# A change to a kernel

A Trainium2 kernel in raw Bass. Each change is traced through the code before it is run; then its result is given, and at the end why.

## The inputs

From the reference program:

~~~python
kernel_name = 'mk_audio_tower_d1_tok_audfeat768_r4_ad7947'
~~~

The reference program's inputs, by name, type and shape:

~~~text
x: float32 [32, 375, 192]
L0_tok_gamma: float32 [192]
L0_tok_beta: float32 [192]
L0_tok_w: float32 [192]
L0_tok_b: float32 [1]
L0_attn_w_qkv: float32 [192, 576]
L0_attn_b_qkv: float32 [576]
L0_attn_w_l: float32 [12, 12]
L0_attn_b_l: float32 [12]
L0_attn_w_w: float32 [12, 12]
L0_attn_b_w: float32 [12]
L0_attn_w_proj: float32 [192, 192]
L0_attn_b_proj: float32 [192]
L0_ffn_router_w: float32 [8, 192]
L0_ffn_Wg: float32 [8, 768, 192]
L0_ffn_Wu: float32 [8, 768, 192]
L0_ffn_Wd: float32 [8, 192, 768]
~~~

## The kernel

This version passes the check below. Parts that the changes do not touch are left out, as marked.

~~~python
import concourse.bass as bass
from concourse import mybir
from contextlib import ExitStack
F32 = mybir.dt.float32
F32R = mybir.dt.float32r
U32 = mybir.dt.uint32
I32 = mybir.dt.int32
ALU = mybir.AluOpType
ACT = mybir.ActivationFunctionType
AX = mybir.AxisListType
B, N, C = 32, 375, 192
KEEP = int(N * 0.7)
H, D = 12, 16
# ... lines 14 to 21 left out
TILE = 88
# ... lines 23 to 41 left out
QUAD = 4
QUADS = H // QUAD
# ... lines 44 to 53 left out
LATE = {"bqk": 4, "wl": 2 * H, "blr": H, "mix": ROWS, "wp": QUADS * C, "bp": C, "rw": 2 * E}
# ... lines 55 to 58 left out
T = B * KEEP
# ... lines 60 to 62 left out
SLOTS = -(-(E * REGION + (TILES + 2) * 128) // 128 ** 2) * 128 ** 2
# ... lines 64 to 67 left out
def build(nc, x, tok, early_w, late_w, WgT, WuT, WdT, out, xs, who, n_rows):
    outer = ExitStack()
    with outer:
        outer.enter_context(nc.allow_non_contiguous_dma(reason="biases and slot numbers"))
        def sem(name):
            return outer.enter_context(nc.semaphore(name))
        def alloc(ctx, name, shape, dt=F32, side=None):
            return ctx.enter_context(nc.sbuf_tensor(name, shape, dt, side=side))
# ... lines 76 to 102 left out
        att = ExitStack()
# ... lines 104 to 118 left out
        nobody = alloc(att, "nobody", [128, 128, 2], U32)
# ... lines 120 to 129 left out
        score = alloc(att, "score", [NP, X_RING, TPP])
        sve = alloc(att, "sve", [NP, TPP])
        sra = alloc(att, "sra", [NP, TPP])
        srb = alloc(att, "srb", [NP, TPP])
        earlier = alloc(att, "earlier", [NP, TPP, N])
        row0 = alloc(att, "row0", [NP, B])
        sc_wide = alloc(att, "sc_wide", [NP, TPP, NP])
        above = alloc(att, "above", [NP, TPP])
        equal = alloc(att, "equal", [NP, TPP])
        place = alloc(att, "place", [NP, X_RING, TPP], U32)
        late = alloc(att, "late", [128, sum(LATE.values())], side="right")
        bqk = late[:, columns(LATE, "bqk")]
        wl = late[:, columns(LATE, "wl")].rearrange("p (j h) -> p j h", j=2)
        blr = late[:, columns(LATE, "blr")]
        mix = late[:, columns(LATE, "mix")]
        wp = late[:, columns(LATE, "wp")].rearrange("p (k c) -> p k c", k=QUADS)
        bp = late[0:TILE, columns(LATE, "bp")]
        rw = late[0:CH, columns(LATE, "rw")].rearrange("p (j e) -> p j e", j=2)
        half = alloc(att, "half", [128, 3], side="right")
        idc = alloc(att, "idc", [TILE, 3], side="right")
        nmax = alloc(att, "nmax", [128, RT], side="right")
        zsum = alloc(att, "zsum", [128, RT], side="right")
        rz = alloc(att, "rz", [128, RT], side="right")
        oT = alloc(att, "oT", [128, QUADS, KEEP], side="right")
        x_res = alloc(att, "x_res", [TILE, 3, C], side="right")
        hres = alloc(att, "hres", [TILE, 3, C], side="right")
        n2 = alloc(att, "n2", [TILE, 3, C], side="right")
        n2T = alloc(att, "n2T", [CH, 2, KEEP], side="right")
        st2 = alloc(att, "st2", [TILE, 3, 6], side="right")
        mv2 = alloc(att, "mv2", [TILE, 3, 2], side="right")
        ve = alloc(att, "ve", [TILE, 3], side="right")
        ra = alloc(att, "ra", [TILE, 3], side="right")
        rb = alloc(att, "rb", [TILE, 3], side="right")
        lg = alloc(att, "lg", [TILE, 3, E], side="right")
        mx = alloc(att, "mx", [TILE, 3, 8], side="right")
        ix = alloc(att, "ix", [TILE, 3, 8], U32, side="right")
        ixf = alloc(att, "ixf", [TILE, 3, 2], side="right")
        oh = alloc(att, "oh", [TILE, 2, 3, E], side="right")
        ohs = alloc(att, "ohs", [TILE, 3, E], side="right")
        dl = alloc(att, "dl", [TILE, 3], side="right")
        ed = alloc(att, "ed", [TILE, 3], side="right")
        ed1 = alloc(att, "ed1", [TILE, 3], side="right")
# ... lines 172 to 179 stand in the diff
        wg, wu = wgu[:, 0, :], wgu[:, 1, :]
        wd = alloc(ffn, "wd", [128, E * (F // 128) * C])
        hh = alloc(ffn, "hh", [128, 2, F])
        who_all = alloc(ffn, "who_all", [128, TILES * 2], U32)
        from_row = alloc(ffn, "from_row", [128, 2], U32)
        to_row = alloc(ffn, "to_row", [128, 2], U32)
        xg = alloc(ffn, "xg", [128, 2, DUP])
        x_hi = alloc(ffn, "x_hi", [128, 2, 2, 128], F32R)
        x_lo = alloc(ffn, "x_lo", [128, 2, 2, 128], F32R)
        sg = alloc(ffn, "sg", [128, F])
        hT = alloc(ffn, "hT", [128, F // 128, 128])
        yo = alloc(ffn, "yo", [128, 2, C])
        w3 = [w.rearrange("p (j e f) -> p j e f", j=3, e=E) for w in (wg, wu)]
        raw3 = [w.bitcast(F32) for w in w3]
        ffn.close()
        dve_passed, pool_passed = sem("dve_passed"), sem("pool_passed")
        pool_c = sem("pool_c")
        consts_ready = sem("consts_ready")
        x_loaded = [sem(f"x_loaded{i}") for i in range(X_RING)]
        tok_loaded = sem("tok_loaded")
        dve_prep, dve_stat, dve_rank, pool_sel = sem("dve_prep"), sem("dve_stat"), sem("dve_rank"), sem("pool_sel")
        dots_ready, score_ready = sem("dots_ready"), sem("score_ready")
        wide_ready, rows_ready, place_ready = sem("wide_ready"), sem("rows_ready"), sem("place_ready")
        scattered = [sem(f"scattered{i}") for i in range(X_RING)]
        w_loaded = sem("w_loaded")
        prep_ready = sem("prep_ready")
        x_in_loaded = sem("x_in_loaded")
        x_res_loaded, x_res_ready = sem("x_res_loaded"), sem("x_res_ready")
        hn_ready, hnT_psum, hnT_ready = sem("hn_ready"), sem("hnT_psum"), sem("hnT_ready")
        q_psum, qs_ready, k_psum, kT_ready = sem("q_psum"), sem("qs_ready"), sem("k_psum"), sem("kT_ready")
        v_psum, v_ready = sem("v_psum"), sem("v_ready")
        qh_hi, qh_lo = sem("qh_hi"), sem("qh_lo")
        bq_ready, q_full_ready = sem("bq_ready"), sem("q_full_ready")
        bl_hi, bl_ready = sem("bl_hi"), sem("bl_ready")
        w_hi_ready, w_lo_ready, hnT_hi, kT_hi = sem("w_hi_ready"), sem("w_lo_ready"), sem("hnT_hi"), sem("kT_hi")
        kT_again = sem("kT_again")
        s_psum, max_done = sem("s_psum"), sem("max_done")
        exp_done, rz_ready, wz_ready = sem("exp_done"), sem("rz_ready"), sem("wz_ready")
        t_psum, p_ready = sem("t_psum"), sem("p_ready")
        u_psum, oT_ready = sem("u_psum"), sem("oT_ready")
        proj_psum, hres_ready, n2_ready = sem("proj_psum"), sem("hres_ready"), sem("n2_ready")
        ve_ready, pool_norm = sem("ve_ready"), sem("pool_norm")
# ... lines 222 to 228 stand in the diff
        h_stored, n_stored = sem("h_stored"), sem("n_stored")
        att_over = sem("att_over")
        wd_loaded = sem("wd_loaded")
        raw_loaded = [[sem(f"{name}_loaded{e}") for e in range(E)] for name in ("gate", "up")]
        first_hi, rest_hi = sem("first_hi"), sem("rest_hi")
        first_split, rest_split = sem("first_split"), sem("rest_split")
        tab_cols, tab_psum = sem("tab_cols"), sem("tab_psum")
        x_hi_ready = sem("x_hi_ready")
        tab_ready = sem("tab_ready")
        dve_tab = sem("dve_tab")
        who_loaded = [sem(f"who_loaded{i}") for i in range(2)]
        index_ready = sem("index_ready")
        added = sem("added")
        xg_loaded = [sem(f"xg_loaded{i}") for i in range(2)]
        xgT_psum, x_lo_ready = sem("xgT_psum"), sem("x_lo_ready")
        gu_psum, silu_done, hh_ready = sem("gu_psum"), sem("silu_done"), sem("hh_ready")
        hT_psum, hT_ready, y_psum, y_ready = sem("hT_psum"), sem("hT_ready"), sem("y_psum"), sem("y_ready")
        block = outer.enter_context(nc.Block())
        class Chain:
            def __init__(self, eng, signal, per):
                self.eng, self.sem, self.per, self.n, self.base = eng, signal, per, 0, 0
            def start(self, n):
                self.base, self.n = n * self.per, 0
            def mark(self, ins):
                self.n += 1
                ins.then_inc(self.sem, 1)
            def sync(self, apart=None):
                if apart is not None:
                    wait_apart(self.eng, self.sem, self.base + self.n, apart)
                else:
                    self.eng.wait_ge(self.sem, self.base + self.n)
            def link(self, ins):
                self.mark(ins)
                self.sync()
            def end(self):
                assert self.n == self.per, (self.n, self.per)
        def wait_apart(eng, signal, value, passed):
            eng.wait_ge(signal, value)
            eng.sem_inc(passed, 1)
        def wait(eng, signal, value):
            if not isinstance(value, int) or value > 0:
                eng.wait_ge(signal, value)
        def batches(eng, body, between={}):
            for b in range(B):
                body(b, b % 2, b > 0, True, b < B - 1)
            body(B, B % 2, True, False, False, between)
        def batches_ahead(eng, body, between=None):
            for b in range(B):
                body(b, b % 2, b > 0, True, b < B - 1, b < B - 2)
            if between is not None:
                between()
            body(B, B % 2, True, False, False, False)
        def w_blocks(j):
            pairs = []
            for i in range(2):
                pairs.append((lambda w, c=i * DUP: w[:, c:c + CA], w_raw[:, j, i * C:i * C + CA]))
                pairs.append((lambda w, c=i * DUP + CA: w[:, c:c + 2 * CB].rearrange("p (a q) -> p a q", a=2),
                              w_raw[:, j, i * C + CA:i * C + C].unsqueeze(1).to_broadcast([128, 2, CB])))
            pairs.append((lambda w: w[:, 2 * DUP:2 * DUP + C], w_raw[:, j, 2 * C:3 * C]))
            return pairs
        def tok_rows(b, t):
# ... lines 290 to 296 stand in the diff
            if r >= lag:
                return [(b, r - lag)] if this else []
            return [(b - 1, r - lag + RT)] if prev else []
        SCORES, TURNED, VALUES = (0, 1, 5), (2, 3), 4
        def score_bank(r):
# ... lines 302 to 308 stand in the diff
        def halves(b, r, step, nxt, this, prev):
            own = [(b, g, j) for (g, j), at in HALF_SLOTS.items() if at[step] == r + RT and this and prev]
# ... lines 311 to 318 stand in the diff
        def _(sp):
            sp.sem_inc(h_stored, 32)
            sp.sem_inc(n_stored, 64)
            xv = x.rearrange("b (p t) c -> p b t c", t=TPP)
            def load_rows(s):
                sp.dma_start(xr[:, s % X_RING, :, 0:C], xv[:, s]).then_inc(x_loaded[s % X_RING], 16)
            load_rows(0)
            sp.dma_start(tokp[:], tok).then_inc(tok_loaded, 16)
            sp.wait_ge(x_loaded[0], 16)
            load_rows(1)
            sp.dma_start(early[:], early_w).then_inc(w_loaded, 16)
            load_rows(2)
            sp.dma_start(late[:], late_w).then_inc(w_loaded, 16)
            def load_x(b):
                sp.dma_start(x_in[:, 0:2, :], xs[bass.ds(b * N, 2 * TILE), :].rearrange("(t p) w -> p t w", p=TILE)).then_inc(x_in_loaded, 16)
                sp.dma_start(x_in[0:SIZES[2], 2, :], xs[bass.ds(b * N + 2 * TILE, SIZES[2]), :]).then_inc(x_in_loaded, 16)
            def load_res(b):
                sp.dma_start(x_res[:, 0:2, :], xs[bass.ds(b * N, 2 * TILE), 0:C].rearrange("(t p) w -> p t w", p=TILE)).then_inc(x_res_loaded, 16)
                sp.dma_start(x_res[0:SIZES[2], 2, :], xs[bass.ds(b * N + 2 * TILE, SIZES[2]), 0:C]).then_inc(x_res_loaded, 16)
            def store(b):
                sp.wait_ge(hres_ready, b + 1)
                sp.dma_start(out[bass.ds(b * KEEP, 2 * TILE), :].rearrange("(t p) w -> p t w", p=TILE), hres[:, 0:2, :]).then_inc(h_stored, 16)
                sp.dma_start(out[tok_rows(b, 2), :], hres[0:SIZES[2], 2, :]).then_inc(h_stored, 16)
                sp.wait_ge(n2_ready, b + 1)
                for c, src in ((slice(0, C), slice(0, C)), (slice(C, DUP), slice(CA, C))):
                    sp.dma_start(n_rows[bass.ds(b * KEEP, 2 * TILE), c].rearrange("(t p) w -> p t w", p=TILE), n2[:, 0:2, src]).then_inc(n_stored, 16)
                    sp.dma_start(n_rows[tok_rows(b, 2), c], n2[0:SIZES[2], 2, src]).then_inc(n_stored, 16)
            def chosen(s):
                sp.wait_ge(scattered[s % X_RING], 16 * TPP * (s // X_RING + 1))
            chosen(0)
            load_x(0)
            load_rows(X_RING)
            chosen(1)
            sp.wait_ge(hn_ready, 1)
            load_x(1)
            load_rows(X_RING + 1)
            sp.wait_ge(blank_ready, 1)
            for k in range(BLANKS):
                sp.dma_start(who.rearrange("(k p n) o -> k p n o", p=128, n=128)[k], nobody[:]).then_inc(ids_zeroed, 16)
            sp.dma_start(n_rows[T:T + 128, :], blank[:]).then_inc(ids_zeroed, 16)
            sp.dma_start(out[T:T + 128, :], blank[:, 0:C]).then_inc(ids_zeroed, 16)
            def body(b, odd, prev, this, nxt, nxt2):
                if nxt2:
                    chosen(b + 2)
                    sp.wait_ge(hn_ready, b + 2)
                    load_x(b + 2)
                if b + 2 + X_RING < B:
                    load_rows(b + 2 + X_RING)
                if prev:
                    store(b - 1)
                if this:
                    load_res(b)
            def load_weights(experts):
                for e in experts:
                    for k in range(2):
                        src = (WgT, WuT)[k][:, e * 2 * F:(e + 1) * 2 * F].rearrange("p (j f) -> p j f", j=2)
                        sp.dma_start(raw3[k][:, 1:3, e, :], src).then_inc(raw_loaded[k][e], 16)
            def heads_over():
                sp.wait_ge(u_psum, 2 * QUADS * B)
                sp.wait_ge(ids_zeroed, 16 * (BLANKS + 2))
                load_weights(range(0, E // 2))
            batches_ahead(sp, body, heads_over)
            load_weights(range(E // 2, E))
            sp.dma_start(wd[:], WdT).then_inc(wd_loaded, 16)
            sp.wait_ge(att_over, 4)
# ... lines 384 to 390 stand in the diff
                    sp.wait_ge(who_loaded[s], 16 * n)
                sp.dma_start(who_all[:, bass.ds(2 * i, 2)], who[bass.ds(at, 128), :]).then_inc(who_loaded[s], 16)
            for s in range(2):
                load_who(s, s, 0)
            with sp.Fori(1, TILES // 2) as n:
                for s in range(2):
                    load_who(2 * n + s, s, n)
            sp.wait_ge(added, 16 * TILES)
        @block.gpsimd
        def _(pool):
            ch = Chain(pool, pool_c, 0)
            ch.link(pool.memset(ident[:], 0.0))
            ch.link(pool.affine_select(out=ident[:], in_=ident[:], compare_op=ALU.not_equal, fill=1.0, base=0,
                                       pattern=[[-1, 128]], channel_multiplier=1))
            ch.link(pool.memset(half[:], -0.5))
            ch.link(pool.memset(earlier[:], 1.0))
            for t in range(TPP):
                ch.link(pool.affine_select(out=earlier[:, t, :].rearrange("p (a q) -> p a q", a=TPP),
                                           in_=earlier[:, t, :].rearrange("p (a q) -> p a q", a=TPP),
                                           compare_op=ALU.is_gt, fill=0.0, base=t,
                                           pattern=[[-1, TPP], [-TPP, NP]], channel_multiplier=TPP))
            ch.link(pool.iota(row0[:], pattern=[[N, B]], base=0, channel_multiplier=0,
                              allow_small_or_imprecise_dtypes=True))
            pool.sem_inc(consts_ready, 1)
            sel_c = Chain(pool, pool_sel, 8)
            def sel_score(s):
                c = sel_c
                c.start(s)
                rstd = xr[:, s % X_RING, :, C + 1]
                wait_apart(pool, dots_ready, s + 1, pool_passed)
                c.link(pool.tensor_scalar(sve[:], rstd, EPS, None, ALU.add))
                c.link(pool.tensor_tensor(sra[:], sve[:], half[0:NP, :], ALU.pow))
                c.link(pool.tensor_tensor(srb[:], sra[:], sra[:], ALU.mult))
                c.mark(pool.tensor_tensor(srb[:], srb[:], sve[:], ALU.mult))
                c.sync(pool_passed)
                c.link(pool.tensor_scalar(srb[:], srb[:], -0.5, 0.5, ALU.mult, ALU.add))
                c.link(pool.tensor_tensor(srb[:], srb[:], sra[:], ALU.mult))
                c.link(pool.tensor_tensor(rstd, srb[:], sra[:], ALU.add))
                c.mark(pool.tensor_tensor(score[:, s % X_RING], dots[:, s % X_RING], rstd, ALU.mult))
                c.sync(pool_passed)
                pool.tensor_scalar(score[:, s % X_RING], score[:, s % X_RING], c0[:, 0:1], None, ALU.add).then_inc(score_ready, 1)
                pool.wait_ge(score_ready, s + 1)
                c.end()
            def scatter(s):
                wait_apart(pool, place_ready, s + 1, pool_passed)
                for t in range(TPP):
                    pool.indirect_dma_start(out=xs, out_offset=bass.IndirectOffsetOnAxis(ap=place[:, s % X_RING, t:t + 1], axis=0),
                                            in_=xr[:, s % X_RING, t, :], in_offset=None).then_inc(scattered[s % X_RING], 16)
# ... lines 439 to 447 left out
            def route_consts():
# ... lines 449 to 461 left out
                ch.link(pool.iota(idc[:], pattern=[[TILE, 3]], base=0, channel_multiplier=1,
# ... lines 463 to 482 left out
            def q_scaled(b, g):
                k = b * NG + g
                wait(pool, qh_lo, 2 * (k - Q_RING + 1))
                n = tiles_of(g)
                for j in range(2):
                    pool.tensor_tensor(q_full[:, k % Q_RING, j, 0:n * ROWS].rearrange("p (r h q) -> p r h q", r=n, h=H),
                                       qs[:, j, GT * QT * g:GT * QT * g + QT * n].rearrange("p (r q) -> p r q", r=n).unsqueeze(2).to_broadcast([128, n, H, QT]),
                                       wl[:, j, :].unsqueeze(1).unsqueeze(3).to_broadcast([128, n, H, QT]),
                                       ALU.mult).then_inc(q_full_ready, 1)
                pool.wait_ge(q_full_ready, 2 * k + 2)
            def k_again(b, odd):
                wait_apart(pool, kT_hi, b + 1, pool_passed)
                par = odd * 4 * KEEP
                pool.tensor_copy(kT[0:CB, par + 3 * KEEP:par + 4 * KEEP], kT[0:CB, par + 2 * KEEP:par + 3 * KEEP]).then_inc(kT_again, 1)
                pool.wait_ge(kT_again, b + 1)
            def residual(b):
                pool.wait_ge(x_res_loaded, 32 * b + 32)
                for t in range(3):
                    n = SIZES[t]
                    ins = pool.tensor_tensor(x_res[0:n, t, :], x_res[0:n, t, :], bp[0:n, :], ALU.add)
                ins.then_inc(x_res_ready, 1)
                pool.wait_ge(x_res_ready, b + 1)
            def normalize(b):
                c = norm_c
                c.start(b)
                wait_apart(pool, ve_ready, b + 1, pool_passed)
                c.link(pool.tensor_scalar(ve[:], mv2[:, :, 1], EPS, None, ALU.add))
                c.link(pool.tensor_tensor(ra[:], ve[:], half[0:TILE, :], ALU.pow))
                c.link(pool.tensor_tensor(rb[:], ra[:], ra[:], ALU.mult))
                c.mark(pool.tensor_tensor(rb[:], rb[:], ve[:], ALU.mult))
                c.sync(pool_passed)
                c.link(pool.tensor_scalar(rb[:], rb[:], -0.5, 0.5, ALU.mult, ALU.add))
                c.link(pool.tensor_tensor(rb[:], rb[:], ra[:], ALU.mult))
                c.link(pool.tensor_tensor(rb[:], rb[:], ra[:], ALU.add))
                wait(pool, n2T_psum, b)
                wait_apart(pool, n_stored, 64 * b + 64, pool_passed)
                for t in range(3):
                    ins = pool.tensor_scalar(n2[:, t, :], hres[:, t, :], mv2[:, t, 0:1], rb[:, t:t + 1], ALU.subtract, ALU.mult)
                ins.then_inc(n2_ready, 1)
                pool.wait_ge(n2_ready, b + 1)
                c.end()
            def send_ids(b, first, count):
                wait_apart(pool, slots_ready, b + 1, pool_passed)
# ... lines 526 to 533 stand in the diff
                if sent:
                    pool.wait_ge(slots_ready, b - 1)
                if prev and this:
                    q_scaled(b, 3)
                if prev:
                    residual(b - 1)
                if sent:
                    send_ids(b - 2, 0, 2)
                if nxt:
                    pool.wait_ge(qs_ready, b + 2)
                    q_scaled(b + 1, 0)
                if b + AHEAD < B:
                    sel_score(b + AHEAD)
                if nxt:
                    k_again(b + 1, 1 - odd)
                    q_scaled(b + 1, 1)
                if prev:
                    normalize(b - 1)
                if nxt:
                    q_scaled(b + 1, 2)
                if b + AHEAD < B:
                    scatter(b + AHEAD)
                if sent:
                    send_ids(b - 2, 2, 4)
                if b == 1:
                    pool.wait_ge(ids_zeroed, 16 * (BLANKS + 2))
            pool.wait_ge(w_loaded, 32)
            pool.wait_ge(qs_ready, 1)
            q_scaled(0, 0)
            k_again(0, 0)
            q_scaled(0, 1)
            scatter(2)
            for g in range(2, NG):
                q_scaled(0, g)
            route_consts()
# ... lines 569 to 575 stand in the diff
                pool.wait_ge(who_loaded[s], 16 * n + 16)
                wait(pool, xgT_psum, i - 1)
                pool.tensor_copy(from_row[:, s:s + 1], who_all[:, bass.ds(2 * i, 1)]).then_inc(index_ready, 1)
            def gather_go(i, s, n):
                pool.indirect_dma_start(out=xg[:, s, :], out_offset=None, in_=n_rows,
                                        in_offset=bass.IndirectOffsetOnAxis(ap=from_row[:, s:s + 1], axis=0)).then_inc(xg_loaded[s], 16)
            def add(i, s):
                wait(pool, added, 16 * i)
                pool.tensor_copy(to_row[:, s:s + 1], who_all[:, bass.ds(2 * i, 1)]).then_inc(index_ready, 1)
            def add_go(i, s):
                pool.indirect_dma_start(out=out, out_offset=bass.IndirectOffsetOnAxis(ap=to_row[:, s:s + 1], axis=0),
                                        in_=yo[:, s, :], in_offset=None, compute_op=ALU.add).then_inc(added, 16)
            def step(i, s, n):
                gather(i, s, n)
                wait_apart(pool, index_ready, 2 * i - 2, pool_passed)
                gather_go(i, s, n)
                add(i - 3, 1 - s)
                pool.wait_ge(index_ready, 2 * i - 1)
                wait_apart(pool, y_ready, i - 2, pool_passed)
                add_go(i - 3, 1 - s)
            for i in range(3):
                gather(i, i % 2, i // 2)
                wait_apart(pool, index_ready, i + 1, pool_passed)
                gather_go(i, i % 2, i // 2)
            step(3, 1, 1)
            with pool.Fori(2, TILES // 2) as n:
                for s in range(2):
                    step(2 * n + s, s, n)
            for i in range(TILES - 3, TILES):
                add(i, i % 2)
                pool.wait_ge(index_ready, TILES + i + 1)
                wait_apart(pool, y_ready, i + 1, pool_passed)
                add_go(i, i % 2)
        @block.scalar
        def _(act):
            def wide(s):
                act.wait_ge(score_ready, s + 1)
                wait(act, rows_ready, s)
                nc.scalar.activation(sc_wide[:], score[:, s % X_RING].unsqueeze(2).to_broadcast([NP, TPP, NP]), ACT.Copy).then_inc(wide_ready, 1)
            def hnT_out(b):
                act.wait_ge(hnT_psum, b + 1)
                for j in range(2):
                    ins = nc.scalar.activation(hnT[:, 2 * j, :], bank[6 + j][:, 0:KEEP], ACT.Copy)
                ins.then_inc(hnT_hi, 1)
            def q_out(b):
                act.wait_ge(q_psum, b + 1)
                wait(act, q_full_ready, 2 * NG * b)
# ... lines 623 to 636 left out
            def q_hi(b, g, j):
# ... lines 638 to 640 left out
                wait(act, s_psum, (b - 1) * RT + GT * g + tiles_of(g))
                nc.scalar.activation(qh[:, 2 * j, g * GW:g * GW + n], q_full[:, k % Q_RING, j, 0:n], ACT.Copy).then_inc(qh_hi, 1)
            def exp_out(b, r):
                act.wait_ge(max_done, b * RT + r + 1)
                wait(act, t_psum, b * RT + r - P_RING + 1)
                nc.scalar.activation(prob[0:ROWS, (b * RT + r) % P_RING, 0:KEEP], score_bank(r)[0:ROWS, 0:KEEP], ACT.Exp,
                                     bias=nmax[0:ROWS, r:r + 1], accum_out=zsum[0:ROWS, r:r + 1]).then_inc(exp_done, 1)
            def mix_scaled(b, r):
                act.wait_ge(rz_ready, b * RT + r + 1)
                wait(act, t_psum, b * RT + r - Z_RING + 1)
                nc.scalar.activation(wz[:, (b * RT + r) % Z_RING, :], mix, ACT.Copy, scale=rz[:, r:r + 1]).then_inc(wz_ready, 1)
            def p_out(b, r):
                n, half = queries_of(r), half_of(r)
                act.wait_ge(t_psum, b * RT + r + 1)
                if r == HALVES[half][0]:
                    wait(act, u_psum, QUADS * (2 * (b - 1) + half + 1))
# ... lines 657 to 662 left out
            def body(b, odd, prev, this, nxt, between={}):
                for r in range(RT):
# ... lines 665 to 672 left out
                    if b + AHEAD < B and r == WIDE:
# ... lines 674 to 678 left out
                    for bb, q in lagging(b, r, LAG_T, prev, this):
                        p_out(bb, q)
                    if this:
                        exp_out(b, r)
                    for bb, q in lagging(b, r, 1, prev, this):
                        mix_scaled(bb, q)
                    for bb, g, j in halves(b, r, 0, nxt, this, prev):
                        q_hi(bb, g, j)
# ... lines 687 to 696 left out
            for row in BL_ROWS:
                ins = nc.scalar.activation(qh[row:row + 1, 3, :].rearrange("p (r h q) -> p r h q", r=RT, h=H),
                                           blr[row:row + 1, :].unsqueeze(1).unsqueeze(3).to_broadcast([1, RT, H, QT]), ACT.Copy)
# ... lines 700 to 705 left out
            def round_weights(experts):
                for e in experts:
                    for k in range(2):
                        act.wait_ge(raw_loaded[k][e], 16)
                        nc.scalar.activation(w3[k][:, 0, e, :], raw3[k][:, 1, e, :], ACT.Copy).then_inc(first_hi, 1)
                        wait(act, rest_split, 2 * e + k - 1)
                        nc.scalar.activation(hh[:, k, :].bitcast(F32R), raw3[k][:, 2, e, :], ACT.Copy, scale=sign[:, 0:1]).then_inc(rest_hi, 1)
            batches(act, body, {N2T: lambda: round_weights((0, 1)), ROUTE + 3: lambda: round_weights((2,))})
            act.wait_ge(ed_ready, B)
# ... lines 715 to 718 left out
            def x_hi_out(i, s):
                act.wait_ge(xgT_psum, i + 1)
                wait(act, gu_psum, PARTS * (i - 1))
                nc.scalar.activation(x_hi[:, s], bank[6][:, 0:256].rearrange("p (j q) -> p j q", j=2), ACT.Copy).then_inc(x_hi_ready, 1)
            def gate(i, k):
                act.wait_ge(gu_psum, PARTS * i + k + 1)
                wait(act, hh_ready, PARTS * (i - 1) + k + 1)
                nc.scalar.activation(sg[:, k * PF:(k + 1) * PF], bank[k][:, 0:PF], ACT.Silu).then_inc(silu_done, 1)
            def hT_out(i):
                act.wait_ge(hT_psum, i + 1)
                wait(act, y_psum, i)
# ... lines 730 to 750 left out
        def _(pe):
# ... lines 752 to 757 left out
            def hnT_in(b):
                pe.wait_ge(hn_ready, b + 1)
                wait(pe, pos_used, b - 1)
# ... lines 761 to 781 left out
            def scores(b, r, odd):
# ... lines 783 to 786 left out
                wait(pe, exp_done, b * RT + r - 2)
# ... lines 788 to 792 left out
            def mix_turn(b, r):
                n = queries_of(r)
                pe.wait_ge(wz_ready, b * RT + r + 1)
                wait(pe, p_ready, b * RT + r - 1)
# ... lines 797 to 801 left out
            def av(b, p, s, odd):
# ... lines 803 to 805 left out
                if s == 0:
                    wait(pe, oT_ready, 2 * b + p)
# ... lines 808 to 813 left out
            def proj(b):
                pe.wait_ge(oT_ready, 2 * (b + 1))
                for t in range(3):
                    n = SIZES[t]
                    dst = bank[6 + t // 2][0:n, (t % 2) * C:(t % 2) * C + C]
                    for k in range(QUADS):
                        ins = pe.matmul(dst, oT[:, k, TILE * t:TILE * t + n], wp[:, k, :], start=(k == 0), stop=(k == QUADS - 1))
# ... lines 821 to 839 left out
            def body(b, odd, prev, this, nxt, between={}):
                for r in range(RT):
                    if r in between:
                        between[r]()
                    if this:
                        scores(b, r, odd)
                    for bb, q in lagging(b, r, LAG_T, prev, this):
                        mix_turn(bb, q)
                    if b + AHEAD < B and r == TURN:
                        wait(pe, oT_ready, 2 * b)
                        turn_scores(b + AHEAD, VALUES)
                    if b + AHEAD < B and r == AV[0]:
                        pe.wait_ge(place_ready, b + AHEAD + 1)
                    for bb, p, s in value_steps(b, r, prev, this):
                        av(bb, p, s, bb % 2)
# ... lines 855 to 898 left out
            pe.wait_ge(pos_psum, B)
# ... lines 900 to 909 left out
            def x_turn(i, s, n):
                pe.wait_ge(xg_loaded[s], 16 * n + 16)
                wait(pe, x_lo_ready, i)
# ... lines 913 to 915 left out
            def gate_up(i, s, k, at):
                pe.wait_ge(x_lo_ready, i + 1)
                wait(pe, hh_ready, PARTS * (i - 1) + k + 1)
                products = ((x_hi[:, s, 0], 0), (x_lo[:, s, 0], 0), (x_hi[:, s, 0], 1), (x_hi[:, s, 1], 2), (x_lo[:, s, 1], 2))
                for n, (xT, tile) in enumerate(products):
                    ins = pe.matmul(bank[k][:, 0:2 * PF].rearrange("p (w f) -> p w f", w=2), xT,
                                    wgu[:, :, bass.ds(at * F + tile * E * F + k * PF, PF)],
                                    start=(n == 0), stop=(n == len(products) - 1))
                ins.then_inc(gu_psum, 1)
            def h_turn(i, s):
                pe.wait_ge(hh_ready, PARTS * i + PARTS)
                wait(pe, hT_ready, i)
# ... lines 928 to 930 left out
            def down(i, at):
                pe.wait_ge(hT_ready, i + 1)
                wait(pe, y_ready, i)
                for c in range(F // 128):
                    ins = pe.matmul(bank[7][:, 0:C], hT[:, c, :], wd[:, bass.ds(at * (F // 128 * C) + c * C, C)],
                                    start=(c == 0), stop=(c == F // 128 - 1))
                ins.then_inc(y_psum, 1)
            def experts(n):
                three = pe.value_load(pair_e[0:1, bass.ds(n, 1)], min_val=0, max_val=E ** 3 - 1)
# ... lines 940 to 961 left out
        def _(dve):
# ... lines 963 to 982 left out
            def row_dots(s):
                stat_c.sync()
                wait(dve, dots_ready, s)
# ... lines 986 to 992 left out
            def count_above(s, t, at):
                if t == 0:
                    rank_c.start(s)
                    wait(dve, place_ready, s)
# ... lines 997 to 1008 left out
            def hn_make(b):
                wait(dve, hnT_psum, b)
# ... lines 1011 to 1037 left out
            def v_out(b, odd):
                dve.wait_ge(v_psum, b + 1)
                wait(dve, u_psum, 2 * QUADS * (b - 1))
# ... lines 1041 to 1051 left out
            def oT_out(b, p):
                first, count, at, n = HALVES[p]
                dve.wait_ge(u_psum, QUADS * (2 * b + p + 1))
                wait(dve, proj_psum, b)
                dve.tensor_copy(oT[:, :, at:at + n], bank[VALUES][:, 0:QUADS * n].rearrange("p (k q) -> p k q", k=QUADS)).then_inc(oT_ready, 1)
# ... lines 1057 to 1064 left out
                dve.wait_ge(h_stored, 32 * b + 32)
                for t in range(3):
                    n = SIZES[t]
                    ins = dve.tensor_tensor(hres[0:n, t, :], bank[6 + t // 2][0:n, (t % 2) * C:(t % 2) * C + C], x_res[0:n, t, :], ALU.add)
                ins.then_inc(hres_ready, 1)
            def norm_out(b):
                c = post_c
                dve.wait_ge(hres_ready, b + 1)
                for t in range(3):
                    c.mark(dve.bn_stats(st2[:, t, :], hres[:, t, :]))
                c.sync(dve_passed)
                for t in range(3):
                    c.mark(dve.bn_aggr(mv2[:, t, :], st2[:, t, :]))
                c.sync()
                dve.sem_inc(ve_ready, 1)
                c.end()
            def route_out(b):
                c = route_c
                c.start(b)
                dve.wait_ge(router_psum, b + 1)
                dve.tensor_copy(lg[:, 0:2, :], bank[6][0:TILE, 0:2 * E].rearrange("p (t e) -> p t e", t=2))
                c.mark(dve.tensor_copy(lg[0:SIZES[2], 2, :], bank[6][0:SIZES[2], 2 * E:3 * E]))
                c.sync(dve_passed)
                for t in range(3):
                    c.mark(dve.max(mx[:, t, :], lg[:, t, :]))
            def route_rank(b):
                c = route_c
                c.sync(dve_passed)
                for t in range(3):
                    c.mark(dve.max_index(ix[:, t, :], mx[:, t, :], lg[:, t, :]))
                c.link(dve.tensor_tensor(dl[:], mx[:, :, 1], mx[:, :, 0], ALU.subtract))
                dve.sem_inc(dl_ready, 1)
                c.mark(dve.tensor_copy(ixf[:], ix[:, :, 0:2]))
            def route_hot(b):
                c = route_c
                c.sync()
                for k in range(2):
                    c.mark(dve.tensor_tensor(oh[:, k], iota8[:], ixf[:, :, k:k + 1].to_broadcast([TILE, 3, E]), ALU.is_equal))
                c.sync()
                c.link(dve.tensor_tensor(ohs[:], oh[:, 0], oh[:, 1], ALU.add))
                c.link(dve.tensor_tensor(ohs[:], ohs[:], valid[:], ALU.mult))
                dve.sem_inc(oh_ready, 1)
            def route_weights(b):
# ... lines 1108 to 1115 stand in the diff
            def slot_out(b):
                c = slot_c
                c.start(b)
                dve.wait_ge(pos_psum, b + 1)
                pre_, tot = bank[7][0:TILE, 0:3 * E].rearrange("p (t e) -> p t e", t=3), bank[7][0:TILE, 3 * E:6 * E]
                for t in range(3):
                    c.mark(dve.tensor_tensor(pos[:, t, :], pre_[:, t, :], run[:], ALU.add))
                    c.link(dve.tensor_tensor(run[:], tot[:, E * t:E * t + E], run[:], ALU.add))
                dve.sem_inc(pos_used, 1)
            def slot_pick(b):
# ... lines 1126 to 1133 stand in the diff
                for r in range(RT):
                    if r in between:
                        between[r]()
                    if this:
                        row_max(b, r)
                    for bb, q in lagging(b, r, 1, prev, this):
                        row_recip(bb, q)
                    for bb, p in values_over(b, r, prev, this):
                        oT_out(bb, p)
                    if nxt and r == HNT + 1:
                        hnT_lo(b + 1)
                    if b + AHEAD < B and r == STATS:
                        row_stats(b + AHEAD)
                    if b + AHEAD < B and r == MEANS:
                        row_means(b + AHEAD)
                    if b + AHEAD < B and r == DOTS:
                        row_dots(b + AHEAD)
                    for i, at in enumerate(RANK):
                        if b + AHEAD < B and r == at:
                            (count_above, count_equal)[i % 2](b + AHEAD, i // 2, VALUES)
                    if b + AHEAD < B and r == RANK[-1]:
                        find_place(b + AHEAD)
                    if nxt and r == KK + 1:
                        k_lo(b + 1, 1 - odd)
                    for bb, g, j in halves(b, r, 1, nxt, this, prev):
                        q_lo(bb, g, j)
                    if prev and r == PROJ + 1:
                        if b == 1:
                            dve.wait_ge(consts_ready, 2)
                        hres_out(b - 1)
                    if prev and r == PROJ + 2:
                        norm_out(b - 1)
                    if nxt and r == VV + 1:
                        v_out(b + 1, 1 - odd)
                    if b + 2 < B and r == HN:
                        hn_make(b + 2)
                    if prev and r == ROUTE + 1:
                        route_out(b - 1)
                    if prev and r == ROUTE + 2:
                        route_rank(b - 1)
                    if prev and r == ROUTE + 3:
                        route_hot(b - 1)
                    if prev and r == ROUTE + 5:
# ... lines 1177 to 1216 left out
            dve.tensor_tensor(qh[low:low + 1, 3, :].rearrange("p (r h q) -> p r h q", r=RT, h=H),
                              blr[low:low + 1, :].unsqueeze(1).unsqueeze(3).to_broadcast([1, RT, H, QT]),
# ... lines 1219 to 1234 left out
            dve.wait_ge(slots_ready, B)
# ... lines 1236 to 1243 left out
            L(dve.tensor_tensor(sums[:], upto8[:], cntf[0:PAIRS, :].unsqueeze(1).to_broadcast([PAIRS, E, E]), ALU.mult))
            L(dve.tensor_reduce(upto[:], sums[:], AX.X, ALU.add))
            L(dve.tensor_tensor(ge[:], tix[:].unsqueeze(2).to_broadcast([PAIRS, 3, E]),
                                upto[:].unsqueeze(1).to_broadcast([PAIRS, 3, E]), ALU.is_ge))
# ... lines 1248 to 1250 left out
            L(dve.tensor_tensor(ge[:], ge[:], jump[0:PAIRS, :].unsqueeze(1).to_broadcast([PAIRS, 3, E]), ALU.mult))
# ... lines 1252 to 1265 left out
            def mult(i, s, k):
                dve.wait_ge(silu_done, PARTS * i + k + 1)
                wait(dve, hT_psum, i - 1)
                dve.tensor_tensor(hh[:, s, k * PF:(k + 1) * PF], sg[:, k * PF:(k + 1) * PF], bank[k][:, PF:2 * PF], ALU.mult).then_inc(hh_ready, 1)
            def y_out(i, s, n):
                dve.wait_ge(y_psum, i + 1)
                dve.wait_ge(who_loaded[s], 16 * n + 16)
                wait(dve, added, 16 * i - 16)
                dve.tensor_scalar(yo[:, s, :], bank[7][:, 0:C], who_all[:, bass.ds(2 * i + 1, 1)].bitcast(F32), None, ALU.mult).then_inc(y_ready, 1)
# ... lines 1275 to 1291 left out
def kernel(x, L0_tok_gamma, L0_tok_beta, L0_tok_w, L0_tok_b, L0_attn_w_qkv, L0_attn_b_qkv, L0_attn_w_l,
# ... lines 1293 to 1297 left out
    def up(w):
        rows = np.asarray(w).reshape(E, F, C).transpose(2, 0, 1)
        last = rows[CA:C]
        return np.stack([rows[0:CA], np.concatenate([last, last])], axis=2).reshape(128, -1)
# ... lines 1302 to 1304 left out
    def halved(rows):
        return np.stack([rows[0:CA], np.concatenate([rows[CA:C], rows[CA:C]])], axis=1)
# ... lines 1307 to 1312 left out
    projecting = np.zeros((QUAD, COLS, QUADS, C), np.float32)
    projecting[:, 0:D] = w_proj.reshape(QUADS, QUAD, D, C).transpose(1, 2, 0, 3)
# ... lines 1315 to 1317 left out
    late = {"bqk": halved(b_qkv[0:2 * C].reshape(2, C).T).transpose(0, 2, 1), "wl": halved(np.repeat(w_l, D, axis=0)),
            "blr": everywhere(L0_attn_b_l), "mix": mixing, "wp": projecting, "bp": everywhere(L0_attn_b_proj), "rw": routing}
    arrays = {
        "x": x, "tok": np.concatenate([everywhere(a)[0:NP] for a in (L0_tok_gamma, L0_tok_beta, L0_tok_w, L0_tok_b)], axis=1),
        "early_w": np.concatenate([early[n].reshape(128, -1) for n in EARLY], axis=1),
        "late_w": np.concatenate([late[n].reshape(128, -1) for n in LATE], axis=1),
# ... lines 1324 to 1329 left out
    xs = nc.dram_tensor("xs", (B * N, XW), F32, kind="Internal").ap()
    who = nc.dram_tensor("who", (SLOTS, 2), U32, kind="Internal").ap()
    n_rows = nc.dram_tensor("n_rows", (T + 128, DUP), F32, kind="Internal").ap()
    build(nc, *ins, out, xs, who, n_rows)
    r = run_bass_kernel_spmd(nc, [arrays], core_ids=[0])
    return r.results[0]["out"][:T].reshape(B, KEEP, C)
~~~

## The check

Each version is built for the chip and then run in the instruction-level simulator with its race detector on. The run must end, and the outputs must be finite and agree with the reference within bounds. A version can fail by a data race, a semaphore race, a deadlock, NaN or inf, wrong values, a read of memory that it has not written, or a refusal by the build. The simulator fills memory that was never written with NaN and refuses most reads of bytes that still belong to an earlier tile. The race detector takes semaphore waits and drains, with what follows from them, as order. Queue order serves between TensorE's matmuls and transposes, except in the row-tile case below; on another engine it does not order a compute instruction's write after an earlier compute instruction's read, whatever the distance. It also counts as data races, when nothing orders them, two engines on one PSUM bank and 32-partition quadrant, reads included; two matmuls from different row tiles of one tiling mode into one bank and quadrant; and two Pool instructions in which different Q7 cores both read or both write the same 16 partitions, the cores being counted from each operand's start partition. A wait on an engine's compute instruction covers its earlier compute instructions. Most reads of SBUF or PSUM bytes last written under another tensor's name are refused, padding included.

## Change 1, to the kernel above

~~~diff
--- before.py
+++ after.py
@@ -172,8 +172,8 @@
         pos = alloc(att, "pos", [TILE, 3, E], side="right")
         posm = alloc(att, "posm", [TILE, 2, 3, E], side="right")
         slots = alloc(att, "slots", [TILE, 3, 2], side="right")
-        slot_u = alloc(att, "slot_u", [TILE, 2, 3], U32, side="right")
-        who_out = alloc(att, "who_out", [TILE, 2, 3, 2], U32, side="right")
+        slot_u = alloc(att, "slot_u", [TILE, 2, 2, 3], U32, side="right")
+        who_out = alloc(att, "who_out", [TILE, 2, 2, 3, 2], U32, side="right")
         att.close()
         ffn = ExitStack()
         wgu = alloc(ffn, "wgu", [128, 2, 3 * E * F], F32R)
@@ -222,7 +222,7 @@
         n2T_psum, n2T_ready, router_psum = sem("n2T_psum"), sem("n2T_ready"), sem("router_psum")
         oh_ready, pos_psum, pos_used = sem("oh_ready"), sem("pos_psum"), sem("pos_used")
         dl_ready, ed_ready = sem("dl_ready"), sem("ed_ready")
-        slots_ready, ids_sent = sem("slots_ready"), sem("ids_sent")
+        slots_ready, ids_sent = sem("slots_ready"), [sem(f"ids_sent{i}") for i in range(2)]
         blank_ready = sem("blank_ready")
         ids_zeroed = sem("ids_zeroed")
         dve_post, dve_route, dve_slot = sem("dve_post"), sem("dve_route"), sem("dve_slot")
@@ -290,7 +290,7 @@
             return bass.ds(b * KEEP + TILE * t, SIZES[t])
         PROJ, N2T, ROUTE, POS = 9, 18, 20, 24
         HN, HNT, QQ, KK, VV = 19, 1, 3, 5, 11
-        AV = (19, 5)
+        AV = (20, 6)
         VALUES_OUT = (23, 8)
         STATS, MEANS, DOTS, WIDE, TURN, RANK = 1, 2, 3, 11, 13, (14, 15, 16, 17, 18, 18)
         def lagging(b, r, lag, prev, this):
@@ -302,7 +302,7 @@
             return bank[SCORES[r % 3]]
         def turned_bank(b, r):
             return bank[TURNED[(b * RT + r) % 2]]
-        HALF_SLOTS = {(0, 0): (7, 9), (0, 1): (9, 12), (1, 0): (19, 20), (1, 1): (20, 21),
+        HALF_SLOTS = {(0, 0): (7, 9), (0, 1): (9, 12), (1, 0): (20, 21), (1, 1): (20, 22),
                       (2, 0): (RT + 3, RT + 5), (2, 1): (RT + 3, RT + 7), (3, 0): (RT + 5, RT + 9), (3, 1): (RT + 5, RT + 9)}
         FIRST_HALVES = {1: (1, 2), 2: (5, 6), 3: (6, 7)}
         assert all(HALF_SLOTS[g, j][0] >= min(RT, GT * (g + 1)) for g in range(NG) for j in range(2))
@@ -311,8 +311,7 @@
             own += [(b, g, j) for g, at in FIRST_HALVES.items() for j in range(2) if at[step] == r and this and not prev]
             return own + [(b + 1, g, j) for (g, j), at in HALF_SLOTS.items() if at[step] == r and nxt]
         def value_steps(b, r, prev, this):
-            steps = [(bb, p, r - AV[p]) for bb, p, have in ((b, 0, this), (b - 1, 1, prev)) if have]
-            return [(bb, p, s) for bb, p, s in steps if 0 <= s < QUADS]
+            return [(bb, p, s) for bb, p, have in ((b, 0, this), (b - 1, 1, prev)) if have and r == AV[p] for s in range(QUADS)]
         def values_over(b, r, prev, this):
             return [(bb, p) for bb, p, have in ((b, 0, this), (b - 1, 1, prev)) if have and r == VALUES_OUT[p]]
         @block.sync
@@ -384,7 +383,8 @@
             sp.wait_ge(n_stored, 64 * B + 64)
             sp.wait_ge(h_stored, 32 * B + 32)
             sp.wait_ge(tab_ready, 1)
-            sp.wait_ge(ids_sent, 16 * 6 * B)
+            for i in range(2):
+                sp.wait_ge(ids_sent[i], 16 * 6 * (B // 2))
             def load_who(i, s, n):
                 at = sp.value_load(tile_at[0:1, bass.ds(i, 1)], min_val=0, max_val=SLOTS - 128)
                 if not isinstance(n, int):
@@ -526,8 +526,8 @@
                 for i in range(first, first + count):
                     t, k = i // 2, i % 2
                     n = SIZES[t]
-                    pool.indirect_dma_start(out=who, out_offset=bass.IndirectOffsetOnAxis(ap=slot_u[0:n, k, t:t + 1], axis=0),
-                                            in_=who_out[0:n, k, t, :], in_offset=None).then_inc(ids_sent, 16)
+                    pool.indirect_dma_start(out=who, out_offset=bass.IndirectOffsetOnAxis(ap=slot_u[0:n, b % 2, k, t:t + 1], axis=0),
+                                            in_=who_out[0:n, b % 2, k, t, :], in_offset=None).then_inc(ids_sent[b % 2], 16)
             norm_c = Chain(pool, pool_norm, 7)
             def body(b, odd, prev, this, nxt, nxt2):
                 sent = b >= 2
@@ -569,7 +569,8 @@
             later_consts()
             batches_ahead(pool, body)
             send_ids(B - 1, 0, 6)
-            pool.wait_ge(ids_sent, 16 * 6 * B)
+            for i in range(2):
+                pool.wait_ge(ids_sent[i], 16 * 6 * (B // 2))
             pool.sem_inc(att_over, 1)
             pool.wait_ge(att_over, 4)
             def gather(i, s, n):
@@ -1108,8 +1109,8 @@
                 c = route_c
                 dve.wait_ge(ed_ready, b + 1)
                 c.link(dve.tensor_scalar(ed1[:], ed[:], 1.0, None, ALU.add))
-                wait(dve, ids_sent, 16 * 6 * b)
-                weights = who_out[:].bitcast(F32)
+                wait(dve, ids_sent[b % 2], 16 * 6 * (b // 2))
+                weights = who_out[:, b % 2].bitcast(F32)
                 c.link(dve.reciprocal(weights[:, 0, :, 1], ed1[:]))
                 c.link(dve.tensor_tensor(weights[:, 1, :, 1], ed[:], weights[:, 0, :, 1], ALU.mult))
                 c.end()
@@ -1126,8 +1127,8 @@
                 c = slot_c
                 c.link(dve.tensor_tensor(posm[:], oh[:], pos[:].unsqueeze(1).to_broadcast([TILE, 2, 3, E]), ALU.mult))
                 c.link(dve.tensor_reduce(slots[:].rearrange("p t k -> p k t"), posm[:], AX.X, ALU.add))
-                dve.tensor_copy(slot_u[:], slots[:].rearrange("p t k -> p k t"))
-                c.link(dve.tensor_copy(who_out[:, :, :, 0], idc[:].unsqueeze(1).to_broadcast([TILE, 2, 3])))
+                dve.tensor_copy(slot_u[:, b % 2], slots[:].rearrange("p t k -> p k t"))
+                c.link(dve.tensor_copy(who_out[:, b % 2, :, :, 0], idc[:].unsqueeze(1).to_broadcast([TILE, 2, 3])))
                 dve.tensor_scalar(idc[:], idc[:], float(KEEP), None, ALU.add).then_inc(slots_ready, 1)
                 c.end()
             def body(b, odd, prev, this, nxt, between={}):
~~~

### Trace

1. The hunks in order.
- `slot_u` becomes [TILE,2,2,3] and `who_out` [TILE,2,2,3,2], both on the right side.
- `ids_sent` becomes two semaphores.
- `AV` goes from (19,5) to (20,6).
- `HALF_SLOTS` for (1,0) goes to (20,21) and for (1,1) to (20,22).
- `value_steps` returns all QUADS = 3 steps at r == AV[p].
- The SP and Pool end waits go over both semaphores, at 16·6·(B//2).
- `send_ids` indexes by b % 2.
- `route_weights` waits `ids_sent[b % 2]` for 96·(b//2) and writes half b % 2.
- `slot_pick` writes half b % 2.

2. Shapes. `slot_u[0:n, b % 2, k, t:t + 1]` is [n,1] and `who_out[0:n, b % 2, k, t, :]` is [n,2], as before. `slot_u[:, b % 2]` is [88,2,3] against slots turned to [88,2,3]. `who_out[:, b % 2, :, :, 0]` is [88,2,3] against the broadcast of idc. `weights[:, 0, :, 1]` is [88,3], like `ed1`. The DVE's b is a Python int, because `batches` unrolls. Every operand is legal.

3. Do the counts meet? Pool body b sends batch b-2, so bodies 2 to 32 send 0 to 30, and `send_ids(B - 1, 0, 6)` sends 31. Each parity gets 16 batches × 6 DMAs × 16 = 1536, and 16·6·16 = 1536 is what SP and Pool wait for. In `route_weights`, b = 0 and b = 1 give value 0, which `wait` skips. b = 2 gives 96 on semaphore 0 (batch 0 sent). b = 17 gives 768 on semaphore 1: the odd batches 1 to 15 are eight, 8·96 = 768. b = 31 gives 15·96 = 1440. All agree.

4. Can the wrong DMAs meet that wait? Several DMAs share each semaphore, and the Trainium skill's DMA page warns that a partial total can be filled by a later DMA. Batch b+2 of the same parity is sent only after `slots_ready` reaches b+3, which the DVE raises after its wait in `route_weights(b+2)` for all 96 of batch b. At the wait for batch b, only same-parity batches up to b-2 can have been issued, and the wait asks for all of them. So it is a full total each time.

5. Is the half free when `slot_pick(b)` writes it? The call lines in the DVE body after `if prev and r == ROUTE + 5:` are left out, so the place of `route_weights` relative to `slot_pick` cannot be read. The change leaves that order alone. The wait of batch b protects half b % 2, last read by the DMAs of batch b-2; the DMAs of b-1 read the other half. `send_ids` waits `slots_ready` at b+1, and that increment is on the DVE's last instruction, which covers its earlier writes of weights, slot_u and column 0.

6. The old wait was also a late join with Pool: the DVE saw `slots_ready` of the previous batch come back through the DMAs. Does anything lose order? `idc` is updated by the `tensor_scalar` that raises `slots_ready`, with no DVE wait on it directly between batches. In `slot_pick(b+1)` two links precede the read of `idc`, and a wait on a later DVE instruction covers the earlier update. The read is linked before the next update. `slots` has links on both sides too.

7. Other Pool readers of DVE data. `mv2` and `hres` are read by `normalize`, which raises `n2_ready`. The turned n2 and the router product follow, and `route_out` waits `router_psum` before the next `hres_out`. The PE lines of that chain are left out, but their semaphores appear in printed waits. `dots` and `place` slots are reused only for rows whose load follows `chosen`, hence follows the scatter. None of these needed `ids_sent`.

8. DRAM `who`: DMAs of batches b and b+1 may now overlap in time. `run` carries counts on from batch to batch, so slots are distinct, and only SIZES[t] rows are sent. The six of one batch were already unordered. The zeroing is waited for by Pool in body 1, before the first send in body 2. This closes.

9. AV, p = 0. Bank 4 is used by `turn_scores` at r = 13, is read by the DVE at ranks 14 to 18, and is written by av at r = 20. The guard `if b + AHEAD < B and r == AV[0]` moves with AV, and in the PE body it stands before the `value_steps` loop. Output stays at r = 23, after r = 20. The old span was 19 to 23, the new one is 20 to 23, a subset in PE order. `u_psum` counts stay QUADS per half, because s still runs 0, 1, 2, and s == 0 still carries the `oT_ready` wait.

10. AV, p = 1. av(b-1,1) runs at r = 6 and `oT_out` at r = 8. `turn_scores` at 13 waits `oT_ready` 2b, which is met at 8. `p_out` for the first row of half 1 waits for av(b-1,1); the PE reaches r = 6 long before that. `v_out(b+1)` at r = 12 waits 2·QUADS·b, also met at r = 6. In body B, r = 6 still runs, so `u_psum` reaches 2·QUADS·B and `heads_over` goes on; ACT's `round_weights` comes only at N2T = 18. Does any PE r below 6 need an av? The waits printed refer to the previous batch or to r = 8 and later. No cycle.

11. HALF_SLOTS. The assert asks (1,j) for at least min(RT, 2·GT), and 20 is above the former, accepted 19. ACT does (1,0) then (1,1) at r = 20, so the `qh_hi` order is kept. The DVE does `q_lo` at 21 and 22, order kept, each after ACT's slot 20. ACT's input comes from Pool's `q_scaled(b + 1, 1)`, placed before `normalize(b - 1)`, and depends on the DVE only through `dots_ready`, earlier `qh_lo` and `kT_hi`. Group 2 starts in the next body at r = 3, so nothing overtakes. If Pool's `q_scaled(b + 1, 2)` had to wait for (1,1), r = 22 would still be reached: `normalize` is already issued, and the scatter behind it serves `hn_make` of the next body.

12. Space. `slot_u` grows by 24 bytes and `who_out` by 48, so little. The total cannot be formed, as other sizes are left out. Weight loads into `wgu` and `wd` start before `att_over`, so they must stay below the right side; 72 bytes could matter only with almost no slack. The printed lines show no collision.

13. Weighing. No fault is found. The riskiest new access is the DVE's write of `who_out[:, b % 2]` while the DMAs of batch b-1 are in flight. It is closed by the other half and by `wait(dve, ids_sent[b % 2], 16 * 6 * (b // 2))`. What is left is hidden PE lines and the right-side layout. The forecast is a pass.

Verdict before the run: it passes the check (chance of passing: 87 in 100).

### Result

The version passed the check. It also gave the right result on a Trainium2 chip.

## Why change 1 passed

A near version failed with a semaphore race:

~~~text
SemaphoreRace: DVE (I-30493) waits for semaphore $168 ids_sent >= 96, which can be met by Pool (I-1087) (incremented it to 48), Pool (I-1090) (incremented it to 64), Pool (I-1093) (incremented it to 80), Pool (I-1096) (incremented it to 96) and also by Pool (I-1193) (incremented it to 144), Pool (I-1196) (incremented it to 160), Pool (I-1199) (incremented it to 176), Pool (I-1202) (incremented it to 192): on hardware the wait may pass after either.
~~~

From that version to this one:

~~~diff
--- before.py
+++ after.py
@@ -223,5 +223,5 @@
         oh_ready, pos_psum, pos_used = sem("oh_ready"), sem("pos_psum"), sem("pos_used")
         dl_ready, ed_ready = sem("dl_ready"), sem("ed_ready")
-        slots_ready, ids_sent = sem("slots_ready"), sem("ids_sent")
+        slots_ready, ids_sent = sem("slots_ready"), [sem(f"ids_sent{i}") for i in range(2)]
         blank_ready = sem("blank_ready")
         ids_zeroed = sem("ids_zeroed")
@@ -384,5 +384,6 @@
             sp.wait_ge(h_stored, 32 * B + 32)
             sp.wait_ge(tab_ready, 1)
-            sp.wait_ge(ids_sent, 16 * 6 * B)
+            for i in range(2):
+                sp.wait_ge(ids_sent[i], 16 * 6 * (B // 2))
             def load_who(i, s, n):
                 at = sp.value_load(tile_at[0:1, bass.ds(i, 1)], min_val=0, max_val=SLOTS - 128)
@@ -527,5 +528,5 @@
                     n = SIZES[t]
                     pool.indirect_dma_start(out=who, out_offset=bass.IndirectOffsetOnAxis(ap=slot_u[0:n, b % 2, k, t:t + 1], axis=0),
-                                            in_=who_out[0:n, b % 2, k, t, :], in_offset=None).then_inc(ids_sent, 16)
+                                            in_=who_out[0:n, b % 2, k, t, :], in_offset=None).then_inc(ids_sent[b % 2], 16)
             norm_c = Chain(pool, pool_norm, 7)
             def body(b, odd, prev, this, nxt, nxt2):
@@ -569,5 +570,6 @@
             batches_ahead(pool, body)
             send_ids(B - 1, 0, 6)
-            pool.wait_ge(ids_sent, 16 * 6 * B)
+            for i in range(2):
+                pool.wait_ge(ids_sent[i], 16 * 6 * (B // 2))
             pool.sem_inc(att_over, 1)
             pool.wait_ge(att_over, 4)
@@ -1108,5 +1110,5 @@
                 dve.wait_ge(ed_ready, b + 1)
                 c.link(dve.tensor_scalar(ed1[:], ed[:], 1.0, None, ALU.add))
-                wait(dve, ids_sent, 16 * 6 * (b - 1))
+                wait(dve, ids_sent[b % 2], 16 * 6 * (b // 2))
                 weights = who_out[:, b % 2].bitcast(F32)
                 c.link(dve.reciprocal(weights[:, 0, :, 1], ed1[:]))
~~~

The easiest place to break is the reuse of `who_out` and `slot_u` halves while the id DMAs of the preceding batch are still in flight. Batch b writes half b % 2, so the DVE needs only the six DMAs of batch b-2 finished. `wait(dve, ids_sent[b % 2], 16 * 6 * (b // 2))` asks for exactly that: at b = 2 it wants 96 on semaphore 0, which only batch 0 can have raised. Batch 2 is sent after `slots_ready` reaches 3, which the DVE raises later.

The near version had both halves but one `ids_sent`, with the wait `16 * 6 * (b - 1)`. At value 96, the DMAs of batch 1 may already be issued and raise the same semaphore. The message shows it: increments to 48 through 96 and also to 144 through 192 can meet `ids_sent >= 96`; the ids are likely batch 0 and batch 1. The rule is in the message, and in the Trainium skill's DMA page: a DMA that a wait does not count must not be in flight on the same semaphore together with the DMAs that the wait counts. The kernel before the change shared one semaphore safely, because `wait(dve, ids_sent, 16 * 6 * b)` asked for everything sent so far. In the passing version each parity's wait does the same.

The trace in hindsight. The forecast was right. Step 4 decided it: it saw that a partial total can be filled by a later DMA and showed that each parity's wait is for all that was issued. Step 3's counts recompute: 96 at b = 2, 768 at b = 17, 1440 at b = 31, 1536 at the end.

Step 9 holds: the old av steps for p = 0 ran at r = 19, 20 and 21, and the new ones all run at r = 20, so the first moves later and the last earlier, and the bank's span up to the output at 23 narrows as claimed.

Step 11 is false in "depends on the DVE only through `dots_ready`, earlier `qh_lo` and `kT_hi`": `pool.wait_ge(slots_ready, b - 1)` and the wait in `send_ids(b - 2, 0, 2)` also stand before `q_scaled(b + 1, 1)`, and the DVE raises `slots_ready`. This is harmless, because that value comes from `slot_pick(b - 2)`, which does not depend on the moved slots of this body.

Steps 5, 7, 10 and 12 rested partly on left-out lines; the pass settles layout and order for the simulator, and the chip run gave the right result.

To carry over. When a buffer fed to DMAs is doubled and its reuse wait is loosened by one batch, check whether DMAs of the next batch can raise the same semaphore, ordered neither after the wait nor after the increments it counts; if so, give each half its own, waited for at the full total issued on it.
